# A change to a kernel

A Trainium2 kernel in raw Bass. Each change is traced through the code before it is run; then its result is given, and at the end why.

## The inputs

From the reference program:

~~~python
kernel_name = 'mk_gnn_ffn_d2_gnn_r16_b7a4e7'
~~~

The reference program's inputs, by name, type and shape:

~~~text
x: float32 [6250, 256]
src: int32 [100000]
dst: int32 [100000]
edge_attr_64: float32 [100000, 64]
L0_gnn_W_fc: float32 [256, 256]
L0_gnn_W_e: float32 [64, 256]
L0_gnn_attn_h: float32 [8, 32]
L0_gnn_attn_e: float32 [8, 32]
L0_gnn_attn_t: float32 [8, 32]
L0_gnn_bias: float32 [8, 32]
L0_ffn_sW1: float32 [256, 256]
L0_ffn_sb1: float32 [256]
L0_ffn_sW2: float32 [256, 128]
L0_ffn_sb2: float32 [128]
L0_ffn_sW3: float32 [128, 256]
L0_ffn_sb3: float32 [256]
L0_ffn_eW1: float32 [4, 256, 128]
L0_ffn_eb1: float32 [4, 128]
L0_ffn_eW2: float32 [4, 128, 64]
L0_ffn_eb2: float32 [4, 64]
L0_ffn_eW3: float32 [4, 64, 256]
L0_ffn_eb3: float32 [4, 256]
L0_ffn_gW: float32 [256, 4]
L0_ffn_gb: float32 [4]
L1_gnn_W_src: float32 [256, 256]
L1_gnn_gamma: float32 [256]
L1_gnn_beta: float32 [256]
L1_ffn_router_w: float32 [32, 256]
L1_ffn_router_b: float32 [32]
L1_ffn_W1: float32 [32, 256, 64]
L1_ffn_b1: float32 [32, 64]
L1_ffn_W2: float32 [32, 64, 256]
L1_ffn_b2: float32 [32, 256]
~~~

## The kernel

This version passes the check below. Parts that the changes do not touch are left out, as marked.

~~~python
from contextlib import ExitStack, contextmanager
import concourse.bass as bass
from concourse import mybir
fp32 = mybir.dt.float32
bf16 = mybir.dt.bfloat16
i32 = mybir.dt.int32
u32 = mybir.dt.uint32
ALU = mybir.AluOpType
ACT = mybir.ActivationFunctionType
AX = mybir.AxisListType
P = 125
N, E, D = 6250, 100000, 256
NT = N // P
EP = 128
ES = 784
EA = EP * ES
EF = E // ES
EL = E - EF * ES
KD = D // 128
# ... lines 20 to 22 left out
NE, EH = 32, 64
HB = NE * EH // 128
NR = N + 2 + EP
RB = (N + 127) // 128
QB = 112
UT = 16
TL = (N + NE * 127) // 128
PW = D + 3
EPS = 1e-5
SLOPE = 0.2
LOW = -1.0e30
SKIP = 4000000
GT = 2
GC = GT * P
ds = bass.ds
# ... lines 38 to 42 left out
def hold(eng, sem, value, pace):
    eng.wait_ge(sem, value)
    eng.sem_inc(pace, 1)
# ... lines 46 to 71 left out
def program(nc, x, src, dst, edge_attr, W_fc, W_e, attn_h, attn_e, attn_t, bias, sW1, sb1, sW2, sb2, sW3, sb3,
            eW1, eb1, eW2, eb2, eW3, eb3, gW, gb, W_src, gamma, beta, router_w, router_b, W1, b1, W2, b2, out):
    ctx = ExitStack()
    def dram(name, shape, dt=fp32):
        return nc.dram_tensor(name, shape, dt, kind="Internal").ap()
    FT = dram("ft_rows", (N, D + H0))
    ETD = dram("et_rows", (N, H0))
    STARTD = dram("et_at_starts", (EA, H0))
    PRED = dram("score_parts", (EA, H0))
# ... lines 81 to 87 stand in the diff
        def sb(stack, name, shape, dt=fp32):
            return stack.enter_context(nc.sbuf_tensor(name, shape, dt))
        def ps(stack, name, shape, dt=fp32):
            return stack.enter_context(nc.psum_tensor(name, shape, dt))
        current = []
        def sem(name):
            current[-1][1].append(current[-1][0].enter_context(nc.semaphore(name)))
            return current[-1][1][-1]
        def gather_sem(name):
            return ctx.enter_context(nc.semaphore(name))
# ... lines 98 to 108 left out
        def sems(name, n):
            return [sem(f"{name}{k}") for k in range(n)]
        sem.gather = lambda name, n=1: [gather_sem(f"{name}{k}") for k in range(n)]
        pace = {e: ctx.enter_context(nc.semaphore(f"pace_{e}")) for e in ("pe", "act", "dve", "pool", "sp")}
        MEAN = sb(ctx, "MEAN", [P, NT])
        RSTD = sb(ctx, "RSTD", [P, NT])
        ST = sb(ctx, "ST", [P, NT * 6])
        ident = sb(ctx, "ident", [128, 128])
        iota = sb(ctx, "iota", [128, 128])
        below = sb(ctx, "below", [128, 128])
        ones = sb(ctx, "ones", [1, 128])
        epsc = sb(ctx, "epsc", [128, 1])
        DEG = sb(ctx, "DEG", [P, NT])
        RDEG = sb(ctx, "RDEG", [P, NT])
        FIRSTI = sb(ctx, "FIRSTI", [128, NT], i32)
        RANKI = sb(ctx, "RANKI", [128, NT], i32)
        SRCT = sb(ctx, "SRCT", [EP, ES], i32)
        RELT = sb(ctx, "RELT", [EP, ES])
        BASEI = sb(ctx, "BASEI", [1, ES], i32)
        GOES = sb(ctx, "GOES", [EP, ES])
# ... lines 129 to 131 left out
        X = GX[0:P, 0:NT * D]
        xm_in, bi_in = sem.gather("xm_in", len(XPARTS)), sem.gather("bias_in")[0]
        with ExitStack() as early:
            a_in = sem.gather("arows", SL)
            CONTU = sb(early, "CONTU", [128, ES // UT * EP + 1], bf16)
            WHOLE = sb(early, "WHOLE", [128, ES // UT])
            with phase():
# ... lines 139 to 145 stand in the diff
                attend(nc, sb, ps, sem, sems, pace, FT, PRED, CONTU, WHOLE, GX, a_in, ident, iota, SRCT, RELT, GOES, BASEI, ACC,
                       F, ffn_weights(F, sW1, sb1, sW2, sb2, sW3, sb3, eW1, eb1, eW2, eb2, eW3, eb3, gW, gb))
                rank_rows(nc, sb, ps, sem, sems, pace, "a", ident, None, ACC, RSUMD, x, X, xm_in, bias, F["BI"], bi_in)
            with phase():
                gated_experts(nc, sb, ps, sem, sems, RSUMD, RANKI, XND, F, xm_in, bi_in, X, ST, MEAN, RSTD, ident, ones, epsc,
                              SORTD)
        with phase(), ExitStack() as s:
            ACC = sb(s, "ACC1", [128, KD * NR])
            sum_segments(nc, sb, ps, sem, sems, pace, "b", XND, iota, SRCT, RELT, BASEI, ACC)
            rank_rows(nc, sb, ps, sem, sems, pace, "b", ident, W_src, ACC, RSUMD)
        M1 = sb(ctx, "M1", [128, KD, NE * EH])
        M2 = sb(ctx, "M2", [EH + 1, NE, D])
# ... lines 158 to 171 stand in the diff
        @block.gpsimd
        def _(pool):
            nc.gpsimd.memset(ident[:, :], 0.0).then_inc(set0, 1)
# ... lines 175 to 182 stand in the diff
            nc.gpsimd.affine_select(out=ident[:, :], in_=ident[:, :], compare_op=ALU.not_equal, fill=1.0,
                                    base=0, pattern=[[-1, 128]], channel_multiplier=1)
            nc.gpsimd.affine_select(out=below[:, :], in_=below[:, :], compare_op=ALU.is_gt, fill=0.0,
                                    base=0, pattern=[[1, 128]], channel_multiplier=-1)
def norm_stats(nc, sb, sem, tag, X, ST, MEAN, RSTD, epsc, rows=False):
    stats_done, sd_done = sem(f"stats_done_{tag}"), sem(f"sd_done_{tag}")
    with ExitStack() as s:
        MV = sb(s, f"MV{tag}", [P, NT, 2])
        SD = sb(s, f"SD{tag}", [P, NT])
        with nc.Block() as block:
            @block.vector
            def _(dve):
# ... lines 195 to 202 left out
                nc.vector.tensor_copy(MEAN[:, :], MV[:, :, 0]).then_inc(stats_done, 1)
                dve.wait_ge(sd_done, 1)
                nc.vector.reciprocal(RSTD[:, :], SD[:, :])
            @block.scalar
            def _(act):
                act.wait_ge(stats_done, 1)
                nc.scalar.activation(SD[:, :], MV[:, :, 1], ACT.Sqrt, bias=epsc[0:P, :]).then_inc(sd_done, 1)
def row_stats(nc, ST, X, i):
# ... lines 211 to 217 stand in the diff
    NGR = NT // GT
    XC = 5
    NX = NT // XC
# ... lines 221 to 223 left out
    with ExitStack() as s:
        X = GX[0:P, 0:NT * D]
# ... lines 226 to 235 left out
        xn = [sb(s, f"xn{k}", [P, GT, D]) for k in range(2)]
# ... lines 237 to 239 left out
        V = sb(s, "V", [EP, ES * H0])
# ... lines 241 to 256 left out
        INC = sb(s, "INC", [P, 2, NT])
        NEQ = sb(s, "NEQ", [P, NT])
        UN = sb(s, "UN", [P, NT])
# ... lines 260 to 272 left out
        pT = ps(s, "pT", [128, 512])
# ... lines 274 to 277 left out
        pQ = ps(s, "pQ", [128, 512])
        idx_set, ld, q_in, w_in, we_in = sem("idx_set"), sem("dst_in"), sem("src_in"), sem("w_in"), sem("we_in")
# ... lines 280 to 282 left out
        v_zero, zero_in = sem("v_zeroed"), sem("starts_zeroed")
# ... lines 284 to 290 left out
        dt_ready, deg_ready, tot, pre, first_ready = (sem("degrees_copied"), sem("degrees_T"), sem("node_totals"),
# ... lines 292 to 303 left out
        with nc.Block() as block:
            @block.sync
            def _(sp):
# ... lines 307 to 344 left out
                sp.dma_start(AE[:, :], attn_e.rearrange("h d -> (h d)").partition_broadcast(128)).then_inc(we_in, 16)
# ... lines 346 to 349 left out
                for c in range(ER):
                    load(c)
# ... lines 352 to 357 stand in the diff
                    if g > 0:
                        load(g - 1 + ER)
                    store(g)
                sp.dma_start(ETD.rearrange("(p i) h -> p (i h)", i=NT), ETS[0:P, :]).then_inc(etd_out, 16)
                n = NGR - 1 + ER
# ... lines 363 to 393 left out
                for h in range(2):
                    a = slice(h * HF * H0, (h + 1) * HF * H0)
                    sp.wait_ge(parts_ready, h + 1)
                    sp.dma_start(pv[:, a], V[:, a]).then_inc(parts_out, 16)
                sp.wait_ge(parts_out, 32)
            @block.gpsimd
            def _(pool):
                nc.gpsimd.memset(ETS[:, :], 0.0).then_inc(ets_zero, 1)
                nc.gpsimd.memset(V[:, :], 0.0).then_inc(v_zero, 1)
# ... lines 403 to 409 stand in the diff
                                            ETS[:, i * H0:(i + 1) * H0], None,
                                            bounds_check=EA - 1, oob_is_err=False).then_inc(st, 16)
                for k in range(2):
                    pool.wait_ge(stored[k], 32 * ((NGR + 1 - k) // 2))
# ... lines 414 to 419 left out
            def _(pe):
# ... lines 421 to 465 left out
                for b in range(NQ):
                    to, o = (pQ, b) if b < 4 else (pS, b - 4)
# ... lines 468 to 497 left out
                late = NGR + 10
# ... lines 499 to 509 left out
            def _(act):
                def copy_edges(c):
                    if c >= 2:
                        act.wait_ge(sc_ready, c - 1)
                    for h in range(2):
                        act.wait_ge(e_T[h], c + 1)
                        w = C // 4 * EP
                        nc.scalar.activation(eT[c % 2][:, h * w:(h + 1) * w], pE[h][:, 0:w], ACT.Copy).then_inc(e_copied[h], 1)
# ... lines 518 to 524 stand in the diff
                    a = slice(q * XC, (q + 1) * XC)
                    nc.scalar.activation(SD[:, a], MV[:, a, 1], ACT.Sqrt, bias=epsc[0:P, :]).then_inc(sd_done, 1)
                def copy_turned(g):
# ... lines 528 to 530 left out
                    nc.scalar.activation(xnT[g % 2][:, :], pT[:, 0:GT * KD * P], ACT.Copy).then_inc(xT_ready, 1)
# ... lines 532 to 559 left out
            def _(dve):
# ... lines 561 to 663 left out
                nc.vector.tensor_copy(TOT[:, :], INC[:, :, NT - 1]).then_inc(tot, 1)
                dve.drain()
                nc.vector.tensor_tensor(INC[:, 0, :], INC[:, 0, :], DEG[:, :], ALU.subtract)
                nc.vector.tensor_tensor(INC[:, 1, :], INC[:, 1, :], NEQ[:, :], ALU.subtract)
                nc.vector.tensor_scalar(UN[:, :], NEQ[:, :], 1.0, -float(SKIP), ALU.subtract, ALU.mult)
# ... lines 669 to 677 stand in the diff
                nc.vector.tensor_tensor_scan(RK[:, :], ONE[:, 0:1].to_broadcast([EP, ES]), RK[:, :], 0.0, ALU.mult, ALU.add)
                dve.drain()
                nc.vector.tensor_copy(TOTR[:, :], RK[:, ES - 1:ES]).then_inc(rtot, 1)
                dve.wait_ge(rpre, 1)
                nc.vector.tensor_scalar(OFF[:, :], pT[:, 0:1], 1.0, None, ALU.subtract)
# ... lines 683 to 711 left out
def attend(nc, sb, ps, sem, sems, pace, FT, PRED, CONTU, WHOLE, GX, g_in, ident, iota, SRCT, RELT, GOES, BASEI, ACC,
# ... lines 713 to 715 left out
    RW = D + H0
    with ExitStack() as s:
# ... lines 718 to 722 left out
        SC = sb(s, "SCT", [EP, H0, UT])
# ... lines 724 to 736 left out
        R = {n: sb(s, f"R_{n}", [H0, UT]) for n in ("pc", "mn", "d0", "d1", "ta", "tw", "tn", "sb", "sn", "be", "aw", "an")}
# ... lines 738 to 749 left out
        pQ = ps(s, "apQ", [128, 512])
        pV = ps(s, "apV", [128, 512])
        pL = ps(s, "apL", [128, 512])
# ... lines 753 to 797 left out
        e_ready, u_ready, v_ready, x_ready = sem("scores_T"), sem("scores_U"), sem("scores_less_max"), sem("scores_exp")
# ... lines 799 to 1018 left out
                    nc.vector.tensor_tensor(R["sb"][:, :], ends_of(GQ), XA[:, 1, :], ALU.mult)
# ... lines 1020 to 1100 left out
def sum_segments(nc, sb, ps, sem, sems, pace, tag, TABLE, iota, SRCT, RELT, BASEI, ACC):
    K = 8
    R = 4
    NG8 = ES // K
    with ExitStack() as s:
# ... lines 1106 to 1123 left out
        with nc.Block() as block:
# ... lines 1125 to 1152 left out
            def _(act):
                def group(r, g, k):
# ... lines 1155 to 1161 left out
                    nc.scalar.activation(HOT[k2][:, :, :], OFF[k2][:, :, :], ACT.Relu, bias=1.0,
                                         scale=-1.0).then_inc(hot[k2], 1)
# ... lines 1164 to 1186 left out
def rank_rows(nc, sb, ps, sem, sems, pace, tag, ident, weight, ACC, RSUMD, x=None, X=None, xm_in=None, bias=None, BI=None,
              bi_in=None):
    K = 7
    with ExitStack() as s:
        col = [sb(s, f"col{tag}{k}", [128, KD * 128]) for k in range(K)]
        row = [sb(s, f"rrow{tag}{k}", [128, D]) for k in range(K)]
        pT = [ps(s, f"pRT{tag}{k}", [128, 512]) for k in range(K)]
        W = sb(s, f"RWT{tag}", [128, KD, D])
        w_in = sem(f"rank_w_in_{tag}")
        c_ready, t_ready, r_ready, r_out = (sems(f"col_ready_{tag}", K), sems(f"rank_T_{tag}", K),
# ... lines 1197 to 1278 left out
def gated_experts(nc, sb, ps, sem, sems, RSUMD, RANKI, XND, F, x_in, bi_in, X, ST, MEAN, RSTD, ident, ones, epsc, SORTD):
    NB = NG * EH2 // 128
    YC = 5
# ... lines 1282 to 1285 left out
    with ExitStack() as s:
        S1, S2, S3, E1, E2, E3, OB3, GW, GBB, B1, B2, C1, C2, SEL, PADT, BI = (F[n] for n in (
            "S1", "S2", "S3", "E1", "E2", "E3", "OB3", "GW", "GBB", "B1", "B2", "C1", "C2", "SEL", "PADT", "BI"))
        Y = [sb(s, f"Y{k}", [128, YC * D]) for k in range(2)]
# ... lines 1290 to 1296 stand in the diff
        xn = [sb(s, f"fxn{k}", [P, D]) for k in range(GT)]
        xT = [sb(s, f"fxT{k}", [128, KD, GC]) for k in range(2)]
        h1 = sb(s, "h1", [128, KD, GC])
# ... lines 1300 to 1306 left out
        pT = ps(s, "fpT", [128, 512])
# ... lines 1308 to 1311 left out
        xn_ready, t_ready, x_ready = sem("fxn_ready"), sem("fxT_psum"), sem("fxT_ready")
        l_ready, w_ready, wt_ready, wt_copied, wb_ready, ex_ready, gx_ready = (
            sem("glogits"), sem("gweights"), sem("gwT"), sem("gwT_copied"), sem("gw_spread"), sem("gexp"), sem("gexp_in"))
        e2_ready, e2w_ready, o_ready, x_done = sem("e2_ready"), sem("e2w_ready"), sems("fout", GT), sem("x_updated")
        o_read, l_read = sems("fout_read", GT), sem("glogits_read")
        m_ready = sems("fmid", 3)
        m_read = sems("fmid_read", 3)
        NM = KD + 1 + NG + NB
        bank = [n % 3 for n in range(NM)]
        per = [bank.count(b) for b in range(3)]
# ... lines 1322 to 1334 stand in the diff
            def _(sp):
                sp.dma_start(SORTD.rearrange("(t p) c -> p t c", p=128),
                             PADT[:, :].unsqueeze(1).to_broadcast([128, TL, PW])).then_inc(cleared, 16)
                nv = XND.rearrange("(p i) d -> p (i d)", i=NT)
                for n, (i0, i1) in enumerate(pieces):
                    sp.wait_ge(n_ready, n + 1)
                    for one in PARTS:
                        sp.dma_start(nv[one, i0 * D:i1 * D], NROW[n % 2][one, 0:(i1 - i0) * D]).then_inc(n_out[n % 2], 16)
# ... lines 1343 to 1350 left out
            def _(dve):
# ... lines 1352 to 1375 left out
                def scale(r):
# ... lines 1377 to 1405 left out
                def normed(g):
                    for m in range(GT):
                        i = g * GT + m
                        nc.vector.tensor_scalar(xn[m][:, :], X[:, ds(i * D, D)], MEAN[:, ds(i, 1)],
                                                RSTD[:, ds(i, 1)], ALU.subtract, ALU.mult).then_inc(xn_ready, 1)
# ... lines 1411 to 1491 left out
                def normed(g, k):
                    act.wait_ge(t_ready, g + 1)
                    nc.scalar.activation(xT[k][:, :, :].rearrange("p c (k q) -> p k c q", q=P),
                                         pT[:, 0:GT * KD * P].rearrange("p (k c q) -> p k c q", c=KD, q=P),
                                         ACT.Copy).then_inc(x_ready, 1)
# ... lines 1497 to 1615 left out
def mean_layer(nc, sb, ps, sem, sems, pace, RSUMD, RANKI, RDEG, gamma, beta, W1, W2, b2, M1, M2, X, ST, MEAN,
               RSTD, ident, epsc):
    K = 5
    with ExitStack() as s:
        GA = sb(s, "GA", [128, KD])
        BE = sb(s, "BE", [128, KD])
# ... lines 1622 to 1636 stand in the diff
            @block.sync
            def _(sp):
                sp.dma_start(GA[:, :], gamma.rearrange("(k p) -> p k", p=128), allow_slow_non_contiguous=True).then_inc(w_in, 16)
                sp.dma_start(BE[:, :], beta.rearrange("(k p) -> p k", p=128), allow_slow_non_contiguous=True).then_inc(w_in, 16)
                n = 32
                for k in range(KD):
                    for q in range(4):
                        a = slice(q * NE // 4, (q + 1) * NE // 4)
                        sp.dma_start(M1[:, k, :].rearrange("p (e h) -> p e h", h=EH)[:, a, :],
                                     W1[a, k * 128:(k + 1) * 128, :].rearrange("e p h -> p e h")).then_inc(w_in, 16)
                        n += 16
                sp.dma_start(M2[0:EH, :, :], W2.rearrange("e h d -> h e d")).then_inc(w_in, 16)
                sp.dma_start(M2[EH:EH + 1, :, :], b2.rearrange("(o e) d -> o e d", o=1)).then_inc(w_in, 16)
# ... lines 1650 to 1702 stand in the diff
                        last.then_inc(t_ready[m], 1)
        agg, sq = sem("bn_agg"), sem("bn_sqrt")
# ... lines 1705 to 1724 left out
        with nc.Block() as block:
            @block.scalar
            def _(act):
                for m in range(K):
                    act.sem_inc(zt_ready[m], 1)
                with act.Fori(0, NT // K) as g:
                    for m in range(K):
                        hold(act, zt_ready[m], g + 1, pace["act"])
                        for c in range(KD):
                            last = nc.scalar.activation(zr[m][:, c, :], Z[:, c, ds((g * K + m) * P, P)], ACT.Relu,
                                                        bias=SH[:, c:c + 1], scale=SC[:, c:c + 1])
                        last.then_inc(zr_ready[m], 1)
            @block.tensor
            def _(pe):
                for m in range(K):
                    pe.sem_inc(zx_done[m], 1)
                with pe.Fori(0, NT // K) as g:
                    for m in range(K):
                        hold(pe, zr_ready[m], g + 1, pace["pe"])
# ... lines 1744 to 1749 stand in the diff
                with dve.Fori(0, NT // K) as g:
                    for m in range(K):
                        hold(dve, zt_ready[m], g + 2, pace["dve"])
                        v = X[:, ds((g * K + m) * D, D)]
                        nc.vector.tensor_tensor(v, v, pT[m][0:P, 0:D], ALU.add).then_inc(zx_done[m], 1)
# ... lines 1755 to 1766 stand in the diff
        FIRST = sb(s, "FIRSTM", [P, NE * NT])
        xn = [sb(s, f"rxn{k}", [P, GT, D]) for k in range(2)]
        xT = [sb(s, f"rxT{k}", [128, KD, GC]) for k in range(2)]
        LG = sb(s, "LGA", [P, NT, NE])
        HOTE = sb(s, "HOTE", [P, NE, NT])
        CUM = sb(s, "CUM", [P, NE, NT])
# ... lines 1773 to 1775 left out
        CTL = sb(s, "CTL", [P, NE])
        OFFS = sb(s, "OFFS", [P, NE])
        UNE = sb(s, "UNE", [P, NE])
        POSF = sb(s, "POSF", [P, NT])
        TEF = sb(s, "TEF", [1, TL])
        TEG = sb(s, "TEG", [1, TL])
# ... lines 1782 to 1787 stand in the diff
        cnt_ready, pre_ready, pay_ready = sem("expert_counts"), sem("expert_prefix"), sem("payload_rows")
        with nc.Block() as block:
# ... lines 1790 to 1796 stand in the diff
                nc.gpsimd.memset(ONEM[:, :], 1.0).then_inc(id_set, 1)
                nc.gpsimd.memset(FIRST[:, :], 1.0).then_inc(id_set, 1)
                nc.gpsimd.iota(IDF[:, :], pattern=[[1, NT]], base=0, channel_multiplier=NT,
                               allow_small_or_imprecise_dtypes=True).then_inc(id_set, 1)
                nc.gpsimd.iota(IDEC[:, :], pattern=[[-1, NE]], base=NE, channel_multiplier=0,
# ... lines 1802 to 1813 stand in the diff
                    if g >= 2:
                        act.wait_ge(l_ready, g - 1)
# ... lines 1816 to 1824 stand in the diff
                for c in range(KD):
                    last = nc.tensor.transpose(pT[0][:, c * NE:(c + 1) * NE], RWN[:, c * 128:(c + 1) * 128], ident[0:NE, 0:NE])
                last.then_inc(rt, 1)
                pe.wait_ge(rw_ready, 1)
                def turn(g):
                    k = g % 2
                    pe.wait_ge(xn_ready, (g + 1) * GT)
                    if g >= 2:
                        pe.wait_ge(x_ready, g - 1)
# ... lines 1834 to 1837 left out
                    last.then_inc(t_ready, 1)
                turn(0)
                for g in range(NGR):
                    k = g % 2
                    if g + 1 < NGR:
                        turn(g + 1)
# ... lines 1844 to 1854 stand in the diff
                nc.tensor.matmul(pC[0:P, 0:NE], below[0:P, 0:P], CNT[:, :], start=True, stop=True)
# ... lines 1856 to 1861 stand in the diff
                    k = g % 2
                    if g >= 2:
                        dve.wait_ge(t_ready, g - 1)
                    for m in range(GT):
                        i = g * GT + m
                        nc.vector.tensor_scalar(xn[k][:, m, :], X[:, i * D:(i + 1) * D], MEAN[:, i:i + 1],
                                                RSTD[:, i:i + 1], ALU.subtract, ALU.mult).then_inc(xn_ready, 1)
                norm(0)
                for g in range(NGR):
# ... lines 1871 to 1878 stand in the diff
                nc.vector.tensor_reduce(MX[:, :], LG[:, :, :], AX.X, ALU.max)
                dve.drain()
                nc.vector.tensor_tensor(LG[:, :, :], LG[:, :, :], over_experts(MX), ALU.is_equal)
                dve.drain()
                dve.wait_ge(id_set, 5)
                nc.vector.tensor_tensor(LG[:, :, :], LG[:, :, :], IDEC[:, :].unsqueeze(1).to_broadcast([P, NT, NE]), ALU.mult)
# ... lines 1885 to 1909 left out
                nc.vector.tensor_tensor(OFFS[:, :], OFFS[:, :], pC[0:P, 0:NE], ALU.add)
                dve.drain()
                nc.vector.tensor_tensor(CUM[:, :, :], CUM[:, :, :], OFFS[:, :].unsqueeze(2).to_broadcast([P, NE, NT]), ALU.add)
                dve.drain()
                nc.vector.tensor_tensor(CUM[:, :, :], CUM[:, :, :], HOTE[:, :, :], ALU.mult)
# ... lines 1915 to 1921 stand in the diff
                    nc.vector.tensor_tensor(ge, iota[0:1, q * HL:(q + 1) * HL].unsqueeze(2).to_broadcast([1, HL, NE]),
                                            CTL[0:1, :].unsqueeze(1).to_broadcast([1, HL, NE]), ALU.is_ge)
# ... lines 1924 to 1926 left out
                nc.vector.tensor_scalar(TEG[:, :], TEF[:, :], float(NE - 1), float(EH), ALU.min, ALU.mult)
                dve.drain()
                nc.vector.tensor_copy(TE1[:, :], TEG[:, :])
# ... lines 1930 to 1936 stand in the diff
    with ExitStack() as s:
        B1B = sb(s, "B1B", [128, NE * EH])
        T = [sb(s, f"sT{k}", [128, PW]) for k in range(TS)]
        ID = [sb(s, f"sID{k}", [128, 1], i32) for k in range(S)]
        xn = [sb(s, f"sxn{k}", [128, D]) for k in range(S)]
        xT = [sb(s, f"sxT{k}", [128, KD * 128]) for k in range(2)]
# ... lines 1943 to 1945 left out
        pT = [ps(s, f"spT{k}", [128, 512]) for k in range(2)]
        pH = [ps(s, f"spH{k}", [128, 512]) for k in range(2)]
# ... lines 1948 to 1954 stand in the diff
        h_psum, h_ready, r_psum, r_ready = sem("sh_psum"), sem("sh_ready"), sem("shT_psum"), sem("shT_ready")
        o_psum, o_ready = sem("so_psum"), sem("so_ready")
        with nc.Block() as block:
            @block.sync
            def _(sp):
                sp.dma_start(B1B[:, :], b1.rearrange("e h -> (e h)").partition_broadcast(128)).then_inc(b_in, 16)
                sp.wait_ge(put, 16 * NT)
                for j in range(TL):
                    if j >= TS:
                        sp.wait_ge(o_ready, j - TS + 1)
                    sp.dma_start(T[j % TS][:, :], SORTD[j * 128:(j + 1) * 128, :]).then_inc(t_in[j % TS], 16)
# ... lines 1966 to 1974 stand in the diff
                                            O[j % S][:, :], None, bounds_check=N - 1, oob_is_err=False).then_inc(out_done[j % S], 16)
                for k in range(S):
                    pool.wait_ge(out_done[k], 16 * ((TL - k + S - 1) // S))
# ... lines 1978 to 2098 left out
~~~

## The check

Each version is built for the chip and then run in the instruction-level simulator with its race detector on. The run must end, and the outputs must be finite and agree with the reference within bounds. A version can fail by a data race, a semaphore race, a deadlock, NaN or inf, wrong values, a read of memory that it has not written, or a refusal by the build. The simulator fills memory that was never written with NaN and refuses most reads of bytes that still belong to an earlier tile.

## Change 1, to the kernel above

~~~diff
--- before.py
+++ after.py
@@ -81,7 +81,7 @@
     CONTD = dram("edge_goes_on", (EA,), bf16)
     CONTP = dram("goes_on_by_tile", (UT, EA // UT), bf16)
     RANKD = dram("edge_rank", (EA,))
-    RSUMD = dram("sums_by_rank", (RB * 128, D))
+    RSUMD = dram("sums_by_rank", (RB * 128 + 1, D))
     XND = dram("normed_rows", (N, D))
     SORTD = dram("rows_by_expert", (TL * 128, PW))
     with ctx:
@@ -139,7 +139,7 @@
                 constants(nc, sem, ident, iota, below, ones, epsc, FIRSTI, RANKI)
                 front(nc, sb, ps, sem, sems, x, src, dst, edge_attr, W_fc, attn_h, attn_t, W_e, attn_e, GX, a_in, ident,
                       iota, below, epsc, FT, ETD, STARTD, PRED, CONTD, CONTP, RANKD, MEAN, RSTD, ST, DEG, RDEG, FIRSTI, RANKI,
-                      SRCT, RELT, GOES, BASEI, CONTU, WHOLE)
+                      SRCT, RELT, GOES, BASEI, CONTU, WHOLE, RSUMD)
             F = ffn_buffers(sb, early)
             with phase(), ExitStack() as s:
                 ACC = sb(s, "ACC0", [128, KD * NR])
@@ -158,14 +158,14 @@
         with phase():
             mean_layer(nc, sb, ps, sem, sems, pace, RSUMD, RANKI, RDEG, gamma, beta, W1, W2, b2, M1, M2, X, ST, MEAN, RSTD,
                        ident, epsc)
-        PAY = sb(ctx, "PAY", [P, NT, PW])
-        POSI = sb(ctx, "POSI", [P, NT], i32)
+        PAY = sb(ctx, "PAY", [128, NT, PW])
+        POSI = sb(ctx, "POSI", [128, NT], i32)
         TE1 = sb(ctx, "TE1", [1, TL], i32)
         TE2 = sb(ctx, "TE2", [1, TL], i32)
         with phase():
             norm_stats(nc, sb, sem, "d", X, ST, MEAN, RSTD, epsc)
-            route_tokens(nc, sb, ps, sem, sems, router_w, router_b, X, MEAN, RSTD, ident, iota, below, ones, PAY, POSI, TE1, TE2)
-            expert_tiles(nc, sb, ps, sem, sems, SORTD, PAY, POSI, TE1, TE2, M1, b1, M2, ident, out)
+            put = route_tokens(nc, sb, ps, sem, sems, router_w, router_b, X, MEAN, RSTD, ident, iota, below, ones, PAY, POSI, TE1, TE2, SORTD)
+            expert_tiles(nc, sb, ps, sem, sems, SORTD, put, TE1, TE2, M1, b1, M2, ident, out)
 def constants(nc, sem, ident, iota, below, ones, epsc, FIRSTI, RANKI):
     set0 = sem("const_set")
     with nc.Block() as block:
@@ -175,8 +175,8 @@
             nc.gpsimd.memset(below[:, :], 1.0).then_inc(set0, 1)
             nc.gpsimd.memset(ones[:, :], 1.0)
             nc.gpsimd.memset(epsc[:, :], EPS)
-            for one in (FIRSTI, RANKI):
-                nc.gpsimd.memset(one[:, :], SKIP)
+            nc.gpsimd.memset(FIRSTI[:, :], SKIP)
+            nc.gpsimd.memset(RANKI[:, :], RB * 128)
             nc.gpsimd.iota(iota[:, :], pattern=[[1, 128]], base=0, channel_multiplier=0,
                            allow_small_or_imprecise_dtypes=True)
             pool.wait_ge(set0, 2)
@@ -211,7 +211,7 @@
     nc.vector.bn_stats(ST[:, ds(i * 6, 6)], X[:, ds(i * D, D)])
 def front(nc, sb, ps, sem, sems, x, src, dst, edge_attr, W_fc, attn_h, attn_t, W_e, attn_e, GX, a_in, ident, iota, below,
           epsc, FT, ETD, STARTD, PRED, CONTD, CONTP, RANKD, MEAN, RSTD, ST, DEG, RDEG, FIRSTI, RANKI, SRCT, RELT, GOES, BASEI,
-          CONTU, WHOLE):
+          CONTU, WHOLE, RSUMD):
     C = 16
     NCH = ES // C
     WX = D + 2 * H0
@@ -352,6 +352,7 @@
                     load_x(2 + c)
                 sp.wait_ge(v_zero, 1)
                 sp.dma_start(STARTD.rearrange("(p j) h -> p (j h)", j=ES), V[:, :]).then_inc(zero_in, 16)
+                sp.dma_start(RSUMD[RB * 128:RB * 128 + 1, :], V[0:1, 0:D]).then_inc(zero_in, 16)
                 for q in range(2 + ER, NX):
                     load_x(q)
                 for g in range(NGR):
@@ -403,7 +404,7 @@
                 pool.wait_ge(etd_out, 16)
                 pool.indirect_dma_start(C0[:, :], None, ETD[:, :],
                                         bass.IndirectOffsetOnAxis(ap=DXI[:, 1:2], axis=0)).then_inc(c0_in, 16)
-                pool.wait_ge(zero_in, 16)
+                pool.wait_ge(zero_in, 32)
                 pool.wait_ge(first_ready, 1)
                 for i in range(NT):
                     pool.indirect_dma_start(STARTD[:, :], bass.IndirectOffsetOnAxis(ap=FIRSTI[:, i:i + 1], axis=0),
@@ -518,7 +519,7 @@
                 def keep(c):
                     act.wait_ge(sc_ready, c + 1)
                     if c == 0:
-                        act.wait_ge(zero_in, 16)
+                        act.wait_ge(zero_in, 32)
                     nc.scalar.activation(V[:, c * C * H0:(c + 1) * C * H0], pS[:, 0:C * H0], ACT.Copy).then_inc(v_ready, 1)
                 def root(q):
                     act.wait_ge(stats_done, q + 1)
@@ -669,9 +670,11 @@
                 nc.vector.tensor_scalar(RDEG[:, :], DEG[:, :], 1.0, None, ALU.max)
                 dve.drain()
                 dve.wait_ge(pre, 1)
-                for n, to in enumerate((FIRSTI, RANKI)):
-                    nc.vector.scalar_tensor_tensor(to[0:P, :], INC[:, n, :], pQ[0:P, 64 + n:65 + n], UN[:, :], ALU.add,
-                                                   ALU.add).then_inc(first_ready, 1)
+                nc.vector.scalar_tensor_tensor(FIRSTI[0:P, :], INC[:, 0, :], pQ[0:P, 64:65], UN[:, :], ALU.add,
+                                               ALU.add).then_inc(first_ready, 1)
+                nc.vector.scalar_tensor_tensor(INC[:, 1, :], INC[:, 1, :], pQ[0:P, 65:66], UN[:, :], ALU.add, ALU.add)
+                dve.drain()
+                nc.vector.tensor_scalar(RANKI[0:P, :], INC[:, 1, :], float(RB * 128), None, ALU.min)
                 nc.vector.reciprocal(RDEG[:, :], RDEG[:, :])
                 nc.vector.tensor_scalar(RK[:, :], CONT[:, :], -1.0, 1.0, ALU.mult, ALU.add)
                 dve.drain()
@@ -1290,7 +1293,7 @@
         MV = [sb(s, f"MVm{k}", [P, NT, 2]) for k in range(2)]
         SD = [sb(s, f"SDm{k}", [P, NT]) for k in range(2)]
         NROW = [sb(s, f"nrow{k}", [P, XC * D]) for k in range(2)]
-        y_zero, y_in, y_free = sem("y_zeroed"), sem.gather("y_in", 2), sem("y_free")
+        y_in, y_free = sem.gather("y_in", 2), sem("y_free")
         n_ready, n_out = sem("nrow_ready"), sems("nrow_out", 2)
         c_ready, r_ready, kc_ready, kr_ready = sem("rows_centred"), sem("rows_scaled"), sem("kept_centred"), sem("kept_scaled")
         cleared = sem("sorted_cleared")
@@ -1322,13 +1325,11 @@
         def gather(pool, q):
             if q >= 2:
                 pool.wait_ge(y_free, q - 1)
-            nc.gpsimd.memset(Y[q % 2][:, :], 0.0).then_inc(y_zero, 1)
-            pool.wait_ge(y_zero, q + 1)
             for m in range(YC):
                 i = q * YC + m
                 pool.indirect_dma_start(Y[q % 2][:, m * D:(m + 1) * D], None, RSUMD[:, :],
-                                        bass.IndirectOffsetOnAxis(ap=RANKI[:, i:i + 1], axis=0),
-                                        bounds_check=N - 1, oob_is_err=False).then_inc(y_in[q % 2], 16)
+                                        bass.IndirectOffsetOnAxis(ap=RANKI[:, i:i + 1], axis=0)
+                                        ).then_inc(y_in[q % 2], 16)
         NGR = NT // GT
         with nc.Block() as block:
             @block.sync
@@ -1622,15 +1623,16 @@
         Z = sb(s, "Z", [128, KD, N])
         BST = sb(s, "BST", [128, KD, NT, 6])
         BMV = sb(s, "BMV", [128, KD, 2])
+        NMR = sb(s, "NMR", [P, NT])
+        nmr = sem("mean_over_sd")
         SC = sb(s, "SC", [128, KD])
         SH = sb(s, "SH", [128, KD])
         Y = [sb(s, f"mY{k}", [128, K * D]) for k in range(2)]
-        idx = [sb(s, f"midx{k}", [128, K], i32) for k in range(2)]
         xn = [sb(s, f"mxn{k}", [P, D]) for k in range(K)]
         z = [sb(s, f"mz{k}", [P, D]) for k in range(K)]
         zr = [sb(s, f"zr{k}", [128, KD, P]) for k in range(K)]
         pT = [ps(s, f"mpT{k}", [128, 512]) for k in range(K)]
-        w_in, y_in, y_free, idx_ready = sem("bn_w_in"), sem.gather("my_in", 2), sems("my_free", 2), sems("midx_ready", 2)
+        w_in, y_in, y_free = sem("bn_w_in"), sem.gather("my_in", 2), sems("my_free", 2)
         x_ready, z_ready, t_ready, b_read = (sems("mxn_ready", K), sems("mz_ready", K), sems("mz_T", K),
                                              sems("mz_copied", K))
         with nc.Block() as block:
@@ -1650,53 +1652,63 @@
                 sp.wait_ge(w_in, n + 32)
             @block.gpsimd
             def _(pool):
-                with pool.Fori(0, NT // (2 * K)) as g:
-                    for k in range(2):
-                        hold(pool, y_free[k], g + 1, pace["pool"])
-                        nc.gpsimd.memset(Y[k][:, :], 0.0).then_inc(idx_ready[k], 1)
-                        nc.gpsimd.tensor_copy(idx[k][:, :], RANKI[:, ds((g * 2 + k) * K, K)]).then_inc(idx_ready[k], 1)
-                        hold(pool, idx_ready[k], g * 2 + 2, pace["pool"])
-                        for m in range(K):
-                            pool.indirect_dma_start(Y[k][:, m * D:(m + 1) * D], None, RSUMD[:, :],
-                                                    bass.IndirectOffsetOnAxis(ap=idx[k][:, m:m + 1], axis=0),
-                                                    bounds_check=N - 1, oob_is_err=False).then_inc(y_in[k], 16)
+                for q in range(NT // K):
+                    if q >= 2:
+                        pool.wait_ge(y_free[q % 2], q // 2)
+                    for m in range(K):
+                        i = q * K + m
+                        pool.indirect_dma_start(Y[q % 2][:, m * D:(m + 1) * D], None, RSUMD[:, :],
+                                                bass.IndirectOffsetOnAxis(ap=RANKI[:, i:i + 1], axis=0)
+                                                ).then_inc(y_in[q % 2], 16)
             @block.vector
             def _(dve):
-                for k in range(2):
-                    dve.sem_inc(y_free[k], 1)
-                with dve.Fori(0, NT // (2 * K)) as g:
-                    for k in range(2):
-                        c5 = g * 2 + k
-                        for m in range(K):
-                            nc.vector.tensor_scalar(xn[m][:, :], X[:, ds((c5 * K + m) * D, D)], MEAN[:, ds(c5 * K + m, 1)],
-                                                    RSTD[:, ds(c5 * K + m, 1)], ALU.subtract, ALU.mult).then_inc(x_ready[m], 1)
-                        hold(dve, y_in[k], g * (16 * K) + 16 * K, pace["dve"])
-                        for m in range(K):
-                            hold(dve, x_ready[m], c5 + 1, pace["dve"])
-                            nc.vector.scalar_tensor_tensor(z[m][:, :], Y[k][0:P, m * D:(m + 1) * D], RDEG[:, ds(c5 * K + m, 1)],
-                                                           xn[m][:, :], ALU.mult, ALU.add).then_inc(z_ready[m], 1)
-                        hold(dve, z_ready[K - 1], c5 + 1, pace["dve"])
-                        dve.sem_inc(y_free[k], 1)
-                        for m in range(K):
-                            hold(dve, b_read[m], c5 + 2, pace["dve"])
-                            for c in range(KD):
-                                nc.vector.bn_stats(BST[:, c, ds(c5 * K + m, 1), :].rearrange("p o f -> p (o f)"),
-                                                   Z[:, c, ds((c5 * K + m) * P, P)])
+                nc.vector.scalar_tensor_tensor(NMR[:, :], MEAN[:, :], -1.0, RSTD[:, :], ALU.mult, ALU.mult).then_inc(nmr, 1)
+                def columns(q):
+                    for m in range(K):
+                        dve.wait_ge(b_read[m], q + 2)
+                        for c in range(KD):
+                            i = q * K + m
+                            nc.vector.bn_stats(BST[:, c, i, :], Z[:, c, i * P:(i + 1) * P])
+                for q in range(NT // K):
+                    dve.wait_ge(y_in[q % 2], 16 * K * (q // 2 + 1))
+                    for m in range(K):
+                        i = q * K + m
+                        dve.wait_ge(x_ready[m], q + 1)
+                        last = nc.vector.scalar_tensor_tensor(z[m][:, :], Y[q % 2][0:P, m * D:(m + 1) * D], RDEG[:, i:i + 1],
+                                                              xn[m][:, :], ALU.mult, ALU.add)
+                        last.then_inc(z_ready[m], 1)
+                    dve.wait_ge(z_ready[K - 1], q + 1)
+                    dve.sem_inc(y_free[q % 2], 1)
+                    if q:
+                        columns(q - 1)
+                columns(NT // K - 1)
             @block.scalar
             def _(act):
-                with act.Fori(0, NT // K) as g:
+                act.wait_ge(nmr, 1)
+                def normed(q):
                     for m in range(K):
-                        hold(act, t_ready[m], g + 1, pace["act"])
-                        nc.scalar.activation(Z[:, :, ds((g * K + m) * P, P)],
-                                             pT[m][:, 0:2 * P].rearrange("p (c q) -> p c q", c=KD), ACT.Copy).then_inc(b_read[m], 1)
+                        i = q * K + m
+                        if q:
+                            act.wait_ge(z_ready[m], q)
+                        nc.scalar.activation(xn[m][:, :], X[:, i * D:(i + 1) * D], ACT.Identity, bias=NMR[:, i:i + 1],
+                                             scale=RSTD[:, i:i + 1]).then_inc(x_ready[m], 1)
+                normed(0)
+                for q in range(NT // K):
+                    for m in range(K):
+                        i = q * K + m
+                        act.wait_ge(t_ready[m], q + 1)
+                        nc.scalar.activation(Z[:, :, i * P:(i + 1) * P], pT[m][:, 0:2 * P].rearrange("p (c q) -> p c q", c=KD),
+                                             ACT.Copy).then_inc(b_read[m], 1)
+                    if q + 1 < NT // K:
+                        normed(q + 1)
             @block.tensor
             def _(pe):
                 for m in range(K):
                     pe.sem_inc(b_read[m], 1)
-                with pe.Fori(0, NT // K) as g:
+                for g in range(NT // K):
                     for m in range(K):
-                        hold(pe, z_ready[m], g + 1, pace["pe"])
-                        hold(pe, b_read[m], g + 1, pace["pe"])
+                        pe.wait_ge(z_ready[m], g + 1)
+                        pe.wait_ge(b_read[m], g + 1)
                         for c in range(KD):
                             last = nc.tensor.transpose(pT[m][:, c * P:(c + 1) * P], z[m][:, c * 128:(c + 1) * 128],
                                                        ident[0:P, 0:P])
@@ -1744,6 +1756,7 @@
                         hold(pe, zx_done[m], g + 1, pace["pe"])
                         for c in range(KD):
                             last = nc.tensor.transpose(pT[m][0:P, c * 128:(c + 1) * 128], zr[m][:, c, :], ident[:, :])
+                        nc.tensor.matmul(pT[m][:, D:D + 128], ident[:, :], ident[:, :], start=True, stop=True)
                         last.then_inc(zt_ready[m], 1)
             @block.vector
             def _(dve):
@@ -1755,12 +1768,12 @@
                     dve.drain()
                     for m in range(K):
                         row_stats(nc, ST, X, g * K + m)
-def route_tokens(nc, sb, ps, sem, sems, router_w, router_b, X, MEAN, RSTD, ident, iota, below, ones, PAY, POSI, TE1, TE2):
+def route_tokens(nc, sb, ps, sem, sems, router_w, router_b, X, MEAN, RSTD, ident, iota, below, ones, PAY, POSI, TE1, TE2, SORTD):
     NGR = NT // GT
     with ExitStack() as s:
         RWN = sb(s, "RWN", [NE, D])
         RW = sb(s, "RW", [128, KD, NE])
-        RB = sb(s, "RB", [1, NE])
+        RBB = sb(s, "RBB", [P, NE])
         ONEM = sb(s, "ONEM", [P, P])
         IDF = sb(s, "IDF", [P, NT])
         IDEC = sb(s, "IDEC", [P, NE])
@@ -1782,6 +1795,7 @@
         pT = [ps(s, f"rpT{k}", [128, 512]) for k in range(2)]
         pL = [ps(s, f"rpL{k}", [128, 512]) for k in range(2)]
         pC = ps(s, "rpC", [128, 512])
+        put, pads, pos_ready = sem.gather("tokens_sorted")[0], sem("pads_set"), sem("positions")
         w_in, rt, rw_ready, id_set = sem("rw_in"), sem("router_T"), sem("router_Tcopied"), sem("ids_set")
         xn_ready, t_ready, x_ready, l_ready, l_read = (sem("rxn_ready"), sem("rxT_psum"), sem("rxT_ready"),
                                                        sem("rlogits"), sem("rlogits_read"))
@@ -1790,7 +1804,7 @@
             @block.sync
             def _(sp):
                 sp.dma_start(RWN[:, :], router_w[:, :]).then_inc(w_in, 16)
-                sp.dma_start(RB[:, :], router_b.rearrange("(o e) -> o e", o=1)).then_inc(w_in, 16)
+                sp.dma_start(RBB[:, :], router_b.partition_broadcast(P)).then_inc(w_in, 16)
                 sp.wait_ge(w_in, 32)
             @block.gpsimd
             def _(pool):
@@ -1802,12 +1816,23 @@
                                allow_small_or_imprecise_dtypes=True).then_inc(id_set, 1)
                 pool.wait_ge(id_set, 4)
                 nc.gpsimd.memset(FIRST[:, :].rearrange("p (e i) -> p e i", i=NT)[:, :, 0], 0.0).then_inc(id_set, 1)
+                nc.gpsimd.memset(POSI[:, :], SKIP).then_inc(id_set, 1)
+                pool.wait_ge(id_set, 6)
+                nc.gpsimd.memset(PAY[96:128, :, :], 0.0).then_inc(pads, 1)
+                pool.wait_ge(pos_ready, 1)
+                pool.wait_ge(pay_ready, NGR + 1)
+                for i in range(NT):
+                    pool.indirect_dma_start(SORTD[:, :], bass.IndirectOffsetOnAxis(ap=POSI[:, i:i + 1], axis=0),
+                                            PAY[:, i, :], None, bounds_check=TL * 128 - 1, oob_is_err=False).then_inc(put, 16)
             @block.scalar
             def _(act):
-                act.wait_ge(id_set, 5)
-                nc.scalar.activation(PAY[:, :, D], MEAN[:, :], ACT.Copy)
-                nc.scalar.activation(PAY[:, :, D + 1], RSTD[:, :], ACT.Copy)
-                nc.scalar.activation(PAY[:, :, PW - 1], IDF[:, :], ACT.Copy).then_inc(pay_ready, 1)
+                def payload(g):
+                    if g == 0:
+                        act.wait_ge(pads, 1)
+                    nc.scalar.activation(PAY[0:P, g * GT:(g + 1) * GT, 0:D],
+                                         X[:, g * GT * D:(g + 1) * GT * D].rearrange("p (m d) -> p m d", d=D),
+                                         ACT.Copy).then_inc(pay_ready, 1)
+                late = 8
                 for g in range(NGR):
                     k = g % 2
                     act.wait_ge(t_ready, g + 1)
@@ -1816,9 +1841,13 @@
                     nc.scalar.activation(xT[k][:, :, :].rearrange("p c (k q) -> p k c q", q=P),
                                          pT[k][:, 0:GT * KD * P].rearrange("p (k c q) -> p k c q", c=KD, q=P),
                                          ACT.Copy).then_inc(x_ready, 1)
-                    nc.scalar.activation(PAY[:, g * GT:(g + 1) * GT, 0:D],
-                                         X[:, g * GT * D:(g + 1) * GT * D].rearrange("p (m d) -> p m d", d=D),
-                                         ACT.Copy).then_inc(pay_ready, 1)
+                    if g >= late:
+                        payload(g - late)
+                for g in range(NGR - late, NGR):
+                    payload(g)
+                nc.scalar.activation(PAY[0:P, :, D], MEAN[:, :], ACT.Copy)
+                nc.scalar.activation(PAY[0:P, :, D + 1], RSTD[:, :], ACT.Copy)
+                nc.scalar.activation(PAY[0:P, :, PW - 1], IDF[:, :], ACT.Copy).then_inc(pay_ready, 1)
             @block.tensor
             def _(pe):
                 pe.wait_ge(w_in, 32)
@@ -1844,11 +1873,13 @@
                     pe.wait_ge(x_ready, g + 1)
                     if g >= 2:
                         pe.wait_ge(l_read, g - 1)
+                    nc.tensor.matmul(pL[k][:, 256:512], ident[:, :], xT[k][:, :, :].rearrange("p c q -> p (c q)")[:, 0:256],
+                                     start=True, stop=True)
                     for m in range(GT):
                         o = pL[k][0:P, m * NE:(m + 1) * NE]
                         for c in range(KD):
-                            nc.tensor.matmul(o, xT[k][:, c, m * P:(m + 1) * P], RW[:, c, :], start=(c == 0), stop=False)
-                        last = nc.tensor.matmul(o, ones[:, 0:P], RB[:, :], start=False, stop=True)
+                            last = nc.tensor.matmul(o, xT[k][:, c, m * P:(m + 1) * P], RW[:, c, :], start=(c == 0),
+                                                    stop=(c == KD - 1))
                     last.then_inc(l_ready, 1)
                 pe.wait_ge(cnt_ready, 1)
                 pe.wait_ge(id_set, 1)
@@ -1856,6 +1887,7 @@
                 nc.tensor.matmul(pC[0:P, NE:2 * NE], ONEM[:, :], CNT[:, :], start=True, stop=True).then_inc(pre_ready, 1)
             @block.vector
             def _(dve):
+                dve.wait_ge(w_in, 32)
                 dve.wait_ge(rt, 1)
                 nc.vector.tensor_copy(RW[:, :, :], pT[0][:, 0:KD * NE].rearrange("p (c e) -> p c e", e=NE)).then_inc(rw_ready, 1)
                 def norm(g):
@@ -1871,8 +1903,9 @@
                     if g + 1 < NGR:
                         norm(g + 1)
                     dve.wait_ge(l_ready, g + 1)
-                    nc.vector.tensor_copy(LG[:, g * GT:(g + 1) * GT, :],
-                                          pL[g % 2][0:P, 0:GT * NE].rearrange("p (k e) -> p k e", e=NE)).then_inc(l_read, 1)
+                    nc.vector.tensor_tensor(LG[:, g * GT:(g + 1) * GT, :],
+                                            pL[g % 2][0:P, 0:GT * NE].rearrange("p (k e) -> p k e", e=NE),
+                                            RBB[:, :].unsqueeze(1).to_broadcast([P, GT, NE]), ALU.add).then_inc(l_read, 1)
                 dve.drain()
                 def over_experts(v):
                     return v[:, :].unsqueeze(2).to_broadcast([P, NT, NE])
@@ -1915,7 +1948,8 @@
                 dve.drain()
                 nc.vector.tensor_reduce(POSF[:, :], CUM[:, :, :].rearrange("p e i -> p i e"), AX.X, ALU.add)
                 dve.drain()
-                nc.vector.tensor_copy(POSI[:, :], POSF[:, :])
+                dve.wait_ge(id_set, 6)
+                nc.vector.tensor_copy(POSI[0:P, :], POSF[:, :]).then_inc(pos_ready, 1)
                 HL = TL // 2
                 ge = HOTE[0:1, :, :].rearrange("p e i -> p (e i)")[:, 0:HL * NE].rearrange("p (j e) -> p j e", e=NE)
                 for q in range(2):
@@ -1930,7 +1964,8 @@
                 nc.vector.tensor_scalar(TEF[:, :], TEG[:, :], float(D // EH), None, ALU.mult)
                 dve.drain()
                 nc.vector.tensor_copy(TE2[:, :], TEF[:, :])
-def expert_tiles(nc, sb, ps, sem, sems, SORTD, PAY, POSI, TE1, TE2, M1, b1, M2, ident, out):
+    return put
+def expert_tiles(nc, sb, ps, sem, sems, SORTD, put, TE1, TE2, M1, b1, M2, ident, out):
     S = 4
     TS = 16
     RG = 16
@@ -1948,7 +1983,6 @@
         pR = [ps(s, f"spR{k}", [128, 512]) for k in range(2)]
         pO = [ps(s, f"spO{k}", [128, 512]) for k in range(2)]
         b_in, one_set = sem("b1_in"), sem("hT_ones")
-        put = sem.gather("tokens_sorted")[0]
         out_done = sem.gather("rows_out", S)
         t_in = sems("sorted_in", TS)
         xn_ready, t_ready, x_ready = sem("sxn_ready"), sem("sxT_psum"), sem("sxT_ready")
@@ -1966,9 +2000,6 @@
                 sp.wait_ge(b_in, 16)
             @block.gpsimd
             def _(pool):
-                for i in range(NT):
-                    pool.indirect_dma_start(SORTD[:, :], bass.IndirectOffsetOnAxis(ap=POSI[:, i:i + 1], axis=0),
-                                            PAY[:, i, :], None).then_inc(put, 16)
                 for j in range(TL):
                     pool.wait_ge(o_ready, j + 1)
                     pool.indirect_dma_start(out[:, :], bass.IndirectOffsetOnAxis(ap=ID[j % S][:, :], axis=0),
~~~

### Trace

**Step 1. The diff, hunk by hunk.**
- `RSUMD` grows to `RB * 128 + 1` = 49 * 128 + 1 = 6273 rows. `front` receives it.
- `PAY` and `POSI` become 128 partitions. `route_tokens` receives `SORTD` and returns `put`; `expert_tiles` takes `put`.
- `constants`: `RANKI` is filled with 6272 instead of `SKIP`.
- `front`: a DMA of `V[0:1, 0:D]` to row 6272; `zero_in` waits become 32; `RANKI` is clamped by `ALU.min`.
- `gated_experts`: the memset of `Y`, `y_zero` and the bounds check go.
- `mean_layer`: loops unrolled, `idx` removed, normalisation moved to ScalarE through `NMR`, and `columns` delayed by one group.
- Third `mean_layer` block: a matmul into `pT[m][:, D:D + 128]`.
- `route_tokens`: `RB` becomes `RBB`, payload copies are delayed, the scatter moves here, a matmul goes into `pL[k][:, 256:512]`, and the bias is added on VectorE.
- `expert_tiles`: its scatter and its `put` are removed.

**Step 2. Who writes row 6272?** SyncE waits `v_zero` 1, then issues two DMAs that read the zeroed `V`, 16 each on `zero_in`. Both printed consumers wait for 32, the full total. ScalarE overwrites `V` in `keep(0)` only after that. `V` has 784*H0 columns, at least 256. Whether `rank_rows` addresses `RSUMD` in a form that accepts 6273 rows is in lines left out.

**Step 3. Ranks.** `UN` is 0 for a node that has edges and 4000000 for one that has none. The sum lands in `INC[:, 1, :]`, a drain follows, then `min` with 6272 goes to `RANKI[0:P, :]`. These values are exact in fp32. Partitions 125 to 127 hold 6272 from the memset. Every index is at most 6272, legal for 6273 rows. `first_ready` loses one increment, but the printed wait is for 1, and the `FIRSTI` write makes it. Later uses of `RANKI` are in later blocks.

**Step 4. Gathers in `gated_experts`.** Does any byte of `Y` need the removed memset? Each gather has 128 legal indices and fills all 128 partitions of its 256 columns; five fill the 1280 columns. Reuse at q = 2 waits `y_free` 1, at q = 9 `y_free` 8. The wait on `y_zero` left together with its increments.

**Step 5. `mean_layer`, gathers.** NT // K = 10 groups. q = 0 and 1 start free. q = 2 waits `y_free[0]` 1, given after q = 0; q = 9 waits `y_free[1]` 4, given after q = 7. VectorE waits `y_in` 80 for q = 0 and 1, 240 for q = 4, 400 for q = 9. No gather of q + 2 is in flight before q is consumed, so no foreign increment fills a count.

**Step 6. `mean_layer`, `z` and `xn`.** `z[m]` for q is now written before `columns(q - 1)`. Can it overwrite data that TensorE still reads? VectorE waits `x_ready[m]` q + 1. ScalarE issues `normed(q)` only after waiting `t_ready[m]` >= q for all five m, so the transposes of q - 1 are finished: for q = 1, `t_ready` 1; for q = 9, 9. `xn[m]` is rewritten after `z_ready[m]` >= q, so its reader is done. `b_read` starts at 1, and `columns(q)` wants q + 2, which needs all q + 1 copies. The chain z(q), transpose, copy, normed(q+1), z(q+1) has no cycle. `NMR` = -mean*rstd is handed to ScalarE by `nmr`; `Identity` with bias and scale pointers gives (x - mean)*rstd.

**Step 7. The added matmul in the third block.** The lines on TensorE are:
`last = nc.tensor.transpose(pT[m][0:P, c * 128:(c + 1) * 128], ...)`
`nc.tensor.matmul(pT[m][:, D:D + 128], ident[:, :], ident[:, :], start=True, stop=True)`
`last.then_inc(zt_ready[m], 1)`
`last` is still the second transpose, so its completion gives `zt_ready[m]`. The matmul after it has no increment.

For g = 0, m = 0 the transposes write fp32 columns 0 to 255. TensorE then starts a matmul into columns 256 to 383 of the same tensor. Meanwhile `zt_ready[0]` has reached 2, counting ScalarE's initial 1. VectorE passes `hold(dve, zt_ready[m], g + 2, ...)` and reads `pT[m][0:P, 0:D]`.

Is the matmul ordered before that read? TensorE completes in order, but the semaphore belongs to the earlier instruction, so it says nothing of the matmul. Is it ordered after? `hold(pe, zx_done[m], g + 1, ...)` stands before the transposes and covers only the previous read. Neither holds.

The bytes are disjoint, but is the bank? Columns 0 to 383 of fp32 are 1536 bytes, inside one 2 KiB bank if `pT[m]` is a bank-wide tensor; its declaration is left out. The Trainium skill's page on PSUM says that a TensorE write and a VectorE read on the same bank and quadrant at once raise `PSUM_COLLISION`, disjoint columns included, and that guarding must go by bank. All four quadrants are touched by both. The same exposure exists for g = 9, and for every m.

**Step 8. The matmul in `route_tokens`.** `pL[k][:, 256:512]` is written before the real matmuls, after `l_read` >= g - 1. `l_ready` comes from the last real matmul, later in order, so VectorE's read follows both. `xT[k]` has 500 columns, of which 256 are read, and its reuse waits `l_ready`. The real groups open and close in turn after it, so the cleared bits harm no partial sum. This placement is sound, unlike the one in step 7.

**Step 9. Payload and scatter.** With `late` = 8, groups 8 to 24 copy payloads 0 to 16 and the tail copies 17 to 24: 25 increments, then one more, 26 = `NGR + 1`. `PAY[96:128]` is zeroed before payload 0 by `pads`. `POSI` is memset before VectorE's copy by `id_set` 6; the wait for 5 still includes the `FIRST` repair, fifth in Pool order. Partitions 125 to 127 hold 4000000, which `bounds_check` 10239 drops. `put` reaches 800, which SyncE awaits in `expert_tiles`; `put`, `PAY` and `POSI` outlive the block.

**Step 10. The bias.** `RBB` is loaded under `w_in`, and VectorE now waits 32 before reading it. The add takes one PSUM input and one SBUF input, which is legal.

**Step 11. Weighing.** The counts, hand-overs and value changes hold. The one fault found is step 7: an unsignalled TensorE write into the bank that VectorE is released to read. It exists for every m and g, though whether the accesses meet in time, and how strictly the check treats disjoint columns of a bank, leaves doubt. The forecast is a PSUM bank conflict; the next risk is the unseen use of `RSUMD` in `rank_rows`.

Verdict before the run: it fails with a data race (chance of passing: 36 in 100).

### Result

The version failed with a data race.

~~~text
PsumBankConflict: PSUM bank conflict (core 0): DVE READ(mpT0) and the earlier PE WRITE(mpT0) both use PSUM bank 0, partitions 0-31, and nothing orders them: the earlier instruction is PE instruction #6572 and engine DVE is only synchronized with PE instructions through #6571.
Prior Instruction I-50562 :  PE Matmult out=[dt.float32@mpT0_set+256:[[512, 128], [1, 128]]] in=[dt.float32@ident_set:[[128, 128], [1, 128]], dt.float32@ident_set:[[128, 128], [1, 128]]] start_tensor_calc=True stop_tensor_calc=True tile_size=(128, 128) tile_position=(0, 0) 
Current Instruction I-50604 : DVE TensorTensor out=[dt.float32@GX_set:R[DVE_tmp_50611][[12800, 125], [1, 256]]] in=[dt.float32@GX_set:R[DVE_tmp_50611][[12800, 125], [1, 256]], dt.float32@mpT0_set:[[512, 125], [1, 256]]] op=AluOpType.add  update:S[z_added0]++1
~~~

## Trying a fix

Step 7 found it. PE #6572 is the filler matmul into `mpT0` from column 256; the DVE add reads columns 0 to 255 of bank 0, released by `zt_ready[m]` on the transpose, #6571. Issuing the filler between `hold(pe, zx_done[m], ...)` and the transposes, as `route_tokens` does, orders it both ways.

~~~diff
--- before.py
+++ after.py
@@ -1755,7 +1755,7 @@
                         hold(pe, zr_ready[m], g + 1, pace["pe"])
                         hold(pe, zx_done[m], g + 1, pace["pe"])
+                        nc.tensor.matmul(pT[m][:, D:D + 128], ident[:, :], ident[:, :], start=True, stop=True)
                         for c in range(KD):
                             last = nc.tensor.transpose(pT[m][0:P, c * 128:(c + 1) * 128], zr[m][:, c, :], ident[:, :])
-                        nc.tensor.matmul(pT[m][:, D:D + 128], ident[:, :], ident[:, :], start=True, stop=True)
                         last.then_inc(zt_ready[m], 1)
             @block.vector
~~~

The wait on `zx_done[m]` puts the filler after the previous VectorE read, and the second transpose, later in TensorE order, signals `zt_ready[m]` for all three writes. No count changes, and no partial sum is open when the filler clears the bank's bits. The remaining risk is a fault in the later `route_tokens` or `expert_tiles`, which the stop may have hidden; their printed counts hold, so passing is likely. Chance of passing: 85 in 100.

The patched version passed the check.

The run confirms that the conflict is gone and no other fault showed; the patched version was not run on a chip. The patch cures the fault and keeps the added matmul and its operands. It gives up the overlap of that matmul with VectorE's read. Putting the increment on the matmul, left after the transposes, is another place to mend, which no run tested. The rest of the change passed only as a whole; no hunk is proven alone.

## Why change 1 failed

The rule that decides is on the Trainium skill's PSUM page: guard by bank and quadrant, not by address. Before the change the next TensorE write into the bank after `last` was the next round's transpose, behind the wait on `zx_done[m]`.

On a chip the matmul directly follows the signalling transpose, so overlap with the read is possible. The page states that a TensorE write meeting a VectorE read there raises `PSUM_COLLISION` and mostly gives the reader wrong data. Not run.

The trace in hindsight. Step 7 decided it, with the right pair and the right missing increment. A statement in it is false: of `pT[m]` it says "its declaration is left out". The diff prints `pT = [ps(s, f"mpT{k}", [128, 512]) for k in range(K)]`. A row is thus 512 * 4 = 2048 bytes, one bank's size, and the message names bank 0 outright. The result settles step 11's doubt: disjoint columns of one bank count as a conflict. The patched version, which moves this one matmul, shows that the unseen use of `RSUMD` in `rank_rows` does not fail the check. The counts of steps 5, 6 and 9 recount correctly.

To carry over. When a TensorE instruction is added after the one whose handle `last` carries the semaphore increment, check whether it writes, with no wait on the other engine in between, a PSUM bank and quadrant that the increment releases to that engine, even in columns that engine never reads.
